# A change to a kernel

A Trainium2 kernel in raw Bass. Each change is traced through the code before it is run; then its result is given, and at the end why.

## The inputs

The reference program's inputs, by name, type and shape:

~~~text
L0_attn_x: float32 [2, 1024, 128]
L0_attn_norm_w: float32 [128]
L0_attn_Wq: float32 [128, 128]
L0_attn_Wk: float32 [128, 128]
L0_attn_Wv: float32 [128, 128]
L0_attn_Wbeta: float32 [8, 128]
L0_attn_bbeta: float32 [8]
L0_attn_Wig: float32 [8, 128]
L0_attn_big: float32 [8]
L0_attn_Wog: float32 [8, 128]
L0_attn_bog: float32 [8]
L0_attn_Wout: float32 [128, 128]
L0_attn_bout: float32 [128]
L0_ffn_wqkv: float32 [2, 128, 1536]
L0_ffn_q_scale: float32 [2, 64]
L0_ffn_k_scale: float32 [2, 64]
L0_ffn_wo: float32 [2, 512, 128]
L0_ffn_ln_g: float32 [2, 128]
L0_ffn_ln_b: float32 [2, 128]
L0_ffn_w1: float32 [2, 128, 682]
L0_ffn_b1: float32 [2, 682]
L0_ffn_w2: float32 [2, 341, 128]
L0_ffn_b2: float32 [2, 128]
L1_attn_wq: float32 [128, 128]
L1_attn_bq: float32 [128]
L1_attn_wk: float32 [128, 128]
L1_attn_bk: float32 [128]
L1_attn_wv: float32 [128, 128]
L1_attn_bv: float32 [128]
L1_attn_wo: float32 [128, 128]
L1_attn_bo: float32 [128]
L1_ffn_w1_w: float32 [512, 128]
L1_ffn_w1_s: float32 [512]
L1_ffn_w2_w: float32 [512, 128]
L1_ffn_w2_s: float32 [512]
L1_ffn_h1_w: float32 [512, 512]
L1_ffn_h1_s: float32 [512]
L1_ffn_h2_w: float32 [512, 512]
L1_ffn_h2_s: float32 [512]
L1_ffn_w3_w: float32 [128, 512]
L1_ffn_w3_s: float32 [128]
L2_attn_gamma: float32 [128]
L2_attn_beta: float32 [128]
L2_attn_W_qkv: float32 [384, 128]
L2_attn_W_out: float32 [128, 128]
L2_ffn_w_gate: float32 [352, 128]
L2_ffn_w_up: float32 [352, 128]
L2_ffn_w_down: float32 [128, 352]
L3_attn_Wq: float32 [128, 128]
L3_attn_Wk: float32 [128, 128]
L3_attn_Wv: float32 [128, 128]
L3_attn_Wo: float32 [128, 128]
L3_attn_Wb: float32 [16, 128]
L3_attn_Wfd: float32 [16, 128]
L3_attn_bfd: float32 [16]
L3_attn_Wsd: float32 [16, 128]
L3_attn_bsd: float32 [16]
L3_attn_Wg: float32 [128, 128]
L3_ffn_w1_w: float32 [512, 128]
L3_ffn_w1_s: float32 [512]
L3_ffn_w2_w: float32 [512, 128]
L3_ffn_w2_s: float32 [512]
L3_ffn_h1_w: float32 [512, 512]
L3_ffn_h1_s: float32 [512]
L3_ffn_h2_w: float32 [512, 512]
L3_ffn_h2_s: float32 [512]
L3_ffn_w3_w: float32 [128, 512]
L3_ffn_w3_s: float32 [128]
~~~

## The kernel

This version passes the check below. Parts that the changes do not touch are left out, as marked.

~~~python
from contextlib import ExitStack
import concourse.bass as bass
from concourse import mybir
ALU = mybir.AluOpType
ACT = mybir.ActivationFunctionType
AX = mybir.AxisListType
F32 = mybir.dt.float32
BF16 = mybir.dt.bfloat16
P = 128
BATCH, SEQ = 2, 1024
TOKENS = BATCH * SEQ
TILES = TOKENS // P
SEQ_TILES = SEQ // P
CHUNK = 512
CHUNKS = TOKENS // CHUNK
PER_CHUNK = CHUNK // P
BANK = 512
LA_HEADS, LA_DIM, LA_WIN = 8, 64, 64
LA_INNER = LA_HEADS * LA_DIM
GLU_HID = 341
GLU_PARTS = [(m * P, min(P, GLU_HID - m * P)) for m in range(-(-GLU_HID // P))]
# ... lines 22 to 24 left out
FA_HEADS, FA_DIM = 16, 8
# ... lines 26 to 64 left out
    at, out = 0, {}
# ... lines 66 to 71 left out
        self.handle, self.done = handle, 0
    def at(self, n):
        return self.handle, self.done + n
class Steps:
    def __init__(self, engine, tally, per_turn=0, turn=None):
        self.engine, self.tally, self.per_turn, self.made = engine, tally, per_turn, 0
# ... lines 78 to 88 left out
        sb = lambda name, shape, dt=F32: ctx.enter_context(nc.sbuf_tensor(name, shape, dt))
        self.x = sb("x", [P, TILES, P])
        self.y = sb("y", [P, TILES, P])
        self.zt = sb("zt", [P, 64 + TOKENS + 64])
        self.ident = sb("ident", [P, P])
# ... lines 94 to 99 left out
        self.areas = [sb("area_a", [P, AREA_A]), sb("area_b", [P, AREA_B])]
        self.psum = ctx.enter_context(nc.psum_tensor("psum", [P, 8, BANK], F32))
        self.mask_at = columns(MASKS)
    def sem(self, name):
        if name not in self.tallies:
            self.tallies[name] = Tally(self.ctx.enter_context(self.nc.semaphore(name)))
        return self.tallies[name]
# ... lines 107 to 109 left out
    def mask(self, name):
        at, n = self.mask_at[name]
        return self.masks[:, at:at + n]
# ... lines 113 to 122 left out
    first, last = -max(at for _, at in order), TILES - min(at for _, at in order)
    def turn(j):
        for step, at in order:
# ... lines 126 to 135 left out
def normalise_block(core, source, out, eps, evacuate=None, rms=False, only_transpose=False):
    nc, psum = core.nc, core.psum
    HALF = TILES // 2
    chain, spread_ready, done_pow, normed, turned, taken = (core.sem(n) for n in (
        "vector_chain", "spread_ready", "rstd_ready", "tile_normalised", "bank_transposed", "bank_evacuated"))
# ... lines 141 to 214 left out
    def __init__(self, core, source, out, eps, names=NAMES, begun=0, behind=0):
        self.core, self.source, self.out, self.eps = core, source, out, eps
        self.begun, self.behind = begun, behind
        (self.counted, self.merged, self.spread_ready, self.rstd_ready, self.normed, self.turned, self.taken) = (
            core.sem(n) for n in names)
# ... lines 220 to 226 left out
        core, nc = self.core, self.core.nc
# ... lines 228 to 237 left out
    def pool_root(self, pool, c):
        if c < self.begun:
            return
        core, nc = self.core, self.core.nc
        pool.wait_ge(*self.spread_ready.at(self.behind + c + 1))
        nc.gpsimd.tensor_tensor(core.rstd[:, self.span(c)], core.spread[:, self.span(c)], core.minus_half[:, self.span(c)],
                                ALU.pow).then_inc(self.rstd_ready.handle, 1)
# ... lines 245 to 247 left out
        core, nc = self.core, self.core.nc
# ... lines 249 to 256 left out
        core, nc = self.core, self.core.nc
# ... lines 258 to 266 left out
        core, nc = self.core, self.core.nc
# ... lines 268 to 270 left out
        for tally in (self.counted, self.merged, self.spread_ready, self.rstd_ready, self.normed, self.turned, self.taken):
            tally.done += CHUNKS
def tokens_product(core, weights, take, offset=0):
    nc, psum, zt = core.nc, core.psum, core.zt
    made, taken, chain = core.sem("tokens_product"), core.sem("tokens_product_taken"), core.sem("vector_chain")
# ... lines 276 to 300 left out
def add_to_x(core, bias=None, also=None):
# ... lines 302 to 311 left out
    nc, psum, zt = core.nc, core.psum, core.zt
    made, turned, chain = core.sem("rotary_product"), core.sem("rotary_taken"), core.sem("vector_chain")
# ... lines 314 to 359 left out
def ternary_ffn(core, area, four_bit=False, ending=False, ahead=False):
    nc, psum, x, zt = core.nc, core.psum, core.x, core.zt
    w = core.weights(area, TERNARY)
    up, silu, gated, hid, acted, low, scaled_up, added = (core.sem(n) for n in (
        "up_product", "silu", "gated", "hidden_product", "gelu", "out_product", "biased_queries", "added"))
    M = TF_PARTS
# ... lines 366 to 370 left out
        sb = lambda name, shape: ctx.enter_context(nc.sbuf_tensor(core.fresh(name), shape, F32))
# ... lines 372 to 513 left out
        for tally, n in ((up, HIDS), (silu, HIDS), (gated, HIDS), (hid, 2 * HIDS), (acted, 2 * HIDS), (low, CHUNKS), (scaled_up, CHUNKS),
                         (added, CHUNKS)):
            tally.done += n
def ternary_ffn_and_next_chunks(core, area):
    ternary_ffn(core, area, ahead=True)
def last_ternary_ffn(core, area):
    ternary_ffn(core, area, ending=True)
def ternary_ffn_and_four_bit_weights(core, area):
    ternary_ffn(core, area, four_bit=True)
def first_l0_ffn(core, area):
    l0_ffn(core, area, opening=True)
def l0_ffn(core, area, opening=False):
    nc, psum, x, y, zt = core.nc, core.psum, core.x, core.y, core.zt
    w = core.weights(area, L0_FFN)
    H, D, W = LA_HEADS, LA_DIM, LA_WIN
# ... lines 529 to 531 left out
     added, tables, cleared) = (
        core.sem(n) for n in (
            "qk_product", "v_product", "squared", "square_sums", "safe_square_sums", "norm_logs", "norm_guesses", "refined", "norms",
            "rotary_products", "rotary_sums", "rotated", "qk_turned", "last_keys_moved", "qk_evacuated", "scores", "tops", "shifted_scores", "probs",
            "probs_turned", "probs_evacuated", "v_evacuated", "values", "sums_inverted", "values_normed", "values_turned", "values_evacuated",
            "out_product", "added", "tables", "cleared"))
# ... lines 538 to 542 left out
    M, HALF = len(GLU_PARTS), P // 2
# ... lines 544 to 546 left out
    first = ChunkNorm(core, x, y, 1e-5, ("opening_stats", "opening_moments", "variances", "inverse_roots", "opening_normed", "x_turned",
                                         "x_taken"))
    first_bank = {0: 7, 1: 5, 2: 6, 3: 7}
    with ExitStack() as ctx:
        sb = lambda name, shape, dt=F32: ctx.enter_context(nc.sbuf_tensor(core.fresh(name), shape, dt))
# ... lines 552 to 558 left out
        qk = sb("qk", [P, 2 * H, D])
# ... lines 560 to 565 left out
        rec = sb("rec", [P, H])
# ... lines 567 to 576 left out
        qk_banks, v_bank, score_banks, prob_banks, out_bank = psum[:, 0:2, :], psum[:, 2, :], psum[:, 3:5, :], psum[:, 5:7, :], psum[:, 7, :]
# ... lines 578 to 621 left out
        def pe_qk(pe, l, n):
# ... lines 623 to 625 left out
            wq = w(f"wqkv{l}")
# ... lines 627 to 661 left out
        def pe_scores(pe, l, n):
# ... lines 663 to 669 left out
                nc.tensor.matmul(score_banks[:, s, :], core.mask("ident"),
                                 core.mask("local")[:, n * P:(n + 1) * P].unsqueeze(1).to_broadcast([P, H // 2, P]),
                                 start=True, stop=False, skip_group_check=True)
            for h in range(K):
                for a in range(2):
                    for s in range(2):
                        rows = slice(D * s, D * s + D)
# ... lines 677 to 840 left out
        def dve_norm_values(dve, l, n):
# ... lines 842 to 845 left out
            got = prob_banks[:, :, 0:H // 2 * (D + 1)].rearrange("p b (h e) -> p b h e", e=D + 1)
# ... lines 847 to 895 left out
        def pool_root(pool, l, c):
            q = l * CHUNKS + c
            pool.wait_ge(*spread_ready.at(q + 1))
            nc.gpsimd.tensor_tensor(rstd[:, c % 2], spread[:, c % 2], core.minus_half[:, 0:PER_CHUNK], ALU.pow).then_inc(rstd_ready.handle, 1)
# ... lines 900 to 939 left out
        def act_gelu(act, l, c, m):
            u, rows = c * M + m, GLU_PARTS[m][1]
# ... lines 942 to 946 left out
        def dve_gate(dve, l, c, m):
            u, rows = c * M + m, GLU_PARTS[m][1]
# ... lines 949 to 1291 left out
        for tally in shifts:
            tally.done += 32 * CHUNKS
        for tally in (qk_made, v_made, squared, summed_squares, sums, logs, guesses, norms, products, rotary_sums, rotated, qk_turned,
                      window_moved, qk_taken, scores, tops, shifted_s, probs, p_turned, p_taken, v_taken, values, recs, o_ready,
                      o_turned, o_taken, out_made, added):
            tally.done += 2 * TILES
        for tally in (up, gelus, gated):
            tally.done += 2 * UPS
        for tally in (halves, merged, spread_ready, rstd_ready, normed, turned, taken, low, fed, biased):
            tally.done += 2 * CHUNKS
        for tally in (summed, next_turned, next_taken):
            tally.done += CHUNKS
def normalise_twice(core, source, out, eps, eps_after, evacuate, once=None, on_pool=None, on_vector=None, on_sync=None):
    nc, psum = core.nc, core.psum
    HALF = TILES // 2
    chain, spread_ready, done_pow, spread_after, pow_after, normed, turned, taken = (core.sem(n) for n in (
# ... lines 1308 to 1311 left out
        after, rstd_after = (ctx.enter_context(nc.sbuf_tensor(core.fresh(n), [P, TILES], F32)) for n in ("spread_after", "rstd_after"))
# ... lines 1313 to 1376 left out
    for tally, n in ((spread_ready, 2), (done_pow, 2), (spread_after, 2), (pow_after, 2), (normed, TILES), (turned, CHUNKS), (taken, CHUNKS)):
        tally.done += n
def l0_attn(core, area):
    nc, psum, x, y, zt = core.nc, core.psum, core.x, core.y, core.zt
    H, D, G, L = GA_HEADS, GA_DIM, 2, SEQ_TILES
    R, S = H // G, 2 * GA_DIM
# ... lines 1383 to 1385 left out
    (prepared, moved, cleared, vg_made, vg_taken, sizes, gate_exps, gates_done, product, rotated, k_sums, k_taken) = (core.sem(n) for n in (
        "constants_prepared", "rows_moved", "wout_cleared", "value_gate_product", "value_gate_taken", "gate_sizes", "gate_exps", "gates_done",
        "rope_product", "rotated", "key_sums", "keys_taken"))
    (rows_made, forms, row_terms, growth, key_factors, forms_taken, exponents, decays, weighted, q_scaled, v_scaled, values, states, outputs,
     out_made, added, biased) = (core.sem(n) for n in (
        "rows_replicated", "forms", "row_terms", "growth", "key_factors", "forms_taken", "exponents", "decays", "scores_weighted",
        "queries_scaled", "values_scaled", "values", "states", "outputs", "out_product", "added", "bias_added"))
    with ExitStack() as ctx:
# ... lines 1394 to 1475 left out
        with nc.Block() as block:
# ... lines 1477 to 1486 left out
            def _(act):
                nc.scalar.add_instruction(mybir.InstLoadActFuncSet(name=nc.get_next_instruction_name(), act_func_set_id=EXP_AND_LN,
                                                                   engine=mybir.EngineType.Activation, ins=[], outs=[]))
# ... lines 1490 to 1527 left out
        rows = sb("ga_rows", [P, 2, 2, H, S])
# ... lines 1529 to 1721 left out
class Stacks:
# ... lines 1723 to 1732 left out
    def place(self, core, engine, which, b, ready=None):
        placed = core.sem(("q_parts_placed", "k_parts_placed")[which])
        to, at = (self.q, 0) if which == 0 else (self.k, self.before)
# ... lines 1736 to 1796 left out
    def placed(self, core):
        for name in ("q_parts_placed", "k_parts_placed"):
            core.sem(name).done += 16 * len(self.PARTS)
def value_tokens(core, out, weights, bias):
# ... lines 1801 to 1807 left out
    def take(g, got, link):
        to = out[:, g * PER_CHUNK:(g + 1) * PER_CHUNK, :, 0:FA_DIM]
        got = got.rearrange("p j (h d) -> p j h d", h=FA_HEADS)
# ... lines 1811 to 1816 left out
def l1_attn(core, area):
    nc, psum, x, y, zt = core.nc, core.psum, core.x, core.y, core.zt
# ... lines 1819 to 1821 left out
    GROUP, PAIRS = 32, BATCH * (FA_HEADS // 2)
# ... lines 1823 to 1836 left out
    bias_added, finished, out_turned, out_taken, out_made, added = (core.sem(n) for n in (
# ... lines 1838 to 1840 left out
    placed = (even_placed, odd_placed)
    with ExitStack() as ctx:
# ... lines 1843 to 1854 left out
        rows = sb("fa_rows", [P, 2, GROUP], BF16)
        rec = sb("fa_rec", [P, 4, 4])
# ... lines 1857 to 1870 left out
        def place(sp, g, sides=(0, 1)):
# ... lines 1872 to 1876 left out
            for which in sides:
                to = (stack_q, stack_k)[which]
# ... lines 1879 to 1966 left out
        def dve_normalise(dve, g, link):
# ... lines 1968 to 1971 left out
            got = psum[:, 6 + g % 2, :].rearrange("p (s g e) -> p s g e", s=4, g=4)
# ... lines 1973 to 1980 left out
        def out_bank(c):
# ... lines 1982 to 2006 left out
        with nc.Block() as block:
# ... lines 2008 to 2036 left out
            def _(pe):
                def product(u):
# ... lines 2039 to 2047 left out
                def value_product(c):
# ... lines 2049 to 2051 left out
                    for j in range(PER_CHUNK):
                        at = (c * PER_CHUNK + j) * P
                        nc.tensor.matmul(psum[:, 6 + c % 2, j * P:(j + 1) * P], zt[:, at:at + P], w("wv"), start=(j == 0), stop=False,
                                         skip_group_check=True)
# ... lines 2056 to 2268 left out
def l2_ffn(core, area):
    nc, psum, x, y, zt = core.nc, core.psum, core.x, core.y, core.zt
# ... lines 2271 to 2282 left out
    with ExitStack() as ctx:
# ... lines 2284 to 2300 left out
        out_bank = lambda c: psum[:, 7 - 3 * (c % 2), :]
# ... lines 2302 to 2364 left out
        def dve_hidden_round(dve, link, c, fill):
            h, own, scale = hidden[:, c % 3, :], step[:, c % 2, :], small[c % 2][1]
# ... lines 2367 to 2439 left out
        def act_take_hidden(act, c, j):
            act.wait_ge(*h_turned.at(c * PER_CHUNK + j + 1))
            if c and j == 0:
                act.wait_ge(*out_made.at(c))
            nc.scalar.copy(hidden_t[:, j, :], back_bank(j)[:, 0:BACK]).then_inc(h_taken.handle, 1)
# ... lines 2445 to 2548 left out
        for tally, n in ((centres, CHUNKS), (centred, CHUNKS - 1), (whole, CHUNKS - 1), (padded, 2), (spreads, CHUNKS), (roots, CHUNKS), (x_exps, CHUNKS), (x_steps, CHUNKS), (x_ready, CHUNKS),
                         (x_turned, CHUNKS), (x_taken, CHUNKS), (products, TILES), (silu, TILES), (gated, TILES), (exps, CHUNKS),
                         (steps, CHUNKS), (ready, CHUNKS + 1), (h_turned, TILES), (h_taken, TILES), (out_made, CHUNKS), (added, CHUNKS)):
            tally.done += n
def l2_attn(core, area):
    nc, psum, x, y, zt = core.nc, core.psum, core.x, core.y, core.zt
# ... lines 2555 to 2579 stand in the diff
        prob = sb("wa_prob", [P, 2, H, KEYS])
        prob_t = sb("wa_prob_t", [P, PAIRS, P])
# ... lines 2582 to 2588 stand in the diff
        def tiles(c):
            return range(c * PER_CHUNK, (c + 1) * PER_CHUNK)
        def group(c):
            return slice(c * PER_CHUNK, (c + 1) * PER_CHUNK)
        def dve_stats(dve, c):
            for i in tiles(c):
                last = nc.vector.bn_stats(core.stats[:, i, :], x[:, i, :])
            last.then_inc(counted.handle, 1)
            dve.wait_ge(*counted.at(c + 1))
            for i in tiles(c):
                last = nc.vector.bn_aggr(core.moments[:, i, :], core.stats[:, i, :])
            last.then_inc(merged.handle, 1)
            dve.wait_ge(*merged.at(c + 1))
            nc.vector.tensor_scalar(core.spread[:, group(c)], core.moments[:, group(c), 1], 1e-5, None, ALU.add).then_inc(spread_ready.handle, 1)
        def dve_after(dve, c, link):
            dve.wait_ge(*rstd_ready.at(c + 1))
            link(nc.vector.tensor_tensor(after[:, group(c)], core.rstd[:, group(c)], core.rstd[:, group(c)], ALU.mult))
            link(nc.vector.tensor_tensor(after[:, group(c)], after[:, group(c)], core.moments[:, group(c), 1], ALU.mult))
            nc.vector.tensor_scalar(after[:, group(c)], after[:, group(c)], 1e-5, None, ALU.add).then_inc(after_ready.handle, 1)
        def dve_normalise(dve, c):
            dve.wait_ge(*root_ready.at(c + 1))
            nc.vector.tensor_tensor(both[:, group(c)], core.rstd[:, group(c)], root_after[:, group(c)], ALU.mult).then_inc(both_ready.handle, 1)
            dve.wait_ge(*both_ready.at(c + 1))
            for i in tiles(c):
                last = nc.vector.tensor_scalar(o[:, i, :], x[:, i, :], core.moments[:, i, 0:1], both[:, i:i + 1], ALU.subtract, ALU.mult)
            last.then_inc(normed_in.handle, 1)
        def dve_keep(dve, c):
            for i in tiles(c):
                last = nc.vector.tensor_scalar(y[:, i, :], x[:, i, :], core.moments[:, i, 0:1], core.rstd[:, i:i + 1], ALU.subtract, ALU.mult)
            last.then_inc(kept.handle, 1)
            dve.wait_ge(*kept.at(2 * c + 1))
            nc.vector.tensor_tensor(x[:, group(c), :], x[:, group(c), :], y[:, group(c), :], ALU.add).then_inc(kept.handle, 1)
        def pool_root(pool, c):
            pool.wait_ge(*spread_ready.at(c + 1))
            nc.gpsimd.tensor_tensor(core.rstd[:, group(c)], core.spread[:, group(c)], core.minus_half[:, group(c)],
                                    ALU.pow).then_inc(rstd_ready.handle, 1)
        def pool_root_after(pool, c):
            pool.wait_ge(*after_ready.at(c + 1))
            nc.gpsimd.tensor_tensor(root_after[:, group(c)], after[:, group(c)], core.minus_half[:, group(c)],
                                    ALU.pow).then_inc(root_ready.handle, 1)
        def turn_in_bank(c):
            return psum[:, 4 + c % 2, :]
        def pe_turn_in(pe, c):
            pe.wait_ge(*normed_in.at(c + 1))
            if c >= 2:
                pe.wait_ge(*taken.at(c - 1))
            for j, i in enumerate(tiles(c)):
                last = nc.tensor.transpose(turn_in_bank(c)[:, j * P:(j + 1) * P], o[:, i, :], core.ident[:])
            last.then_inc(turned.handle, 1)
        def act_take_in(act, c):
# ... lines 2639 to 2669 stand in the diff
            for j, i in enumerate(tiles(c)):
                last = nc.tensor.transpose(turn_banks[:, 0, j * P:(j + 1) * P], o[:, i, :], core.ident[:])
            last.then_inc(out_turned.handle, 1)
        def act_take_out(act, c):
            act.wait_ge(*out_turned.at(c + 1))
            if c >= 2:
                act.wait_ge(*out_made.at(c - 1))
            nc.scalar.copy(o_t[:, c % 2, :], turn_banks[:, 0, :]).then_inc(out_taken.handle, 1)
        def pe_out(pe, c):
            pe.wait_ge(*out_taken.at(c + 1))
            pe.wait_ge(*p_taken.at(2 * min((c + 1) * PER_CHUNK + 2, TILES)))
            for j in range(PER_CHUNK):
                last = nc.tensor.matmul(turn_banks[:, 1, j * P:(j + 1) * P], o_t[:, c % 2, j * P:(j + 1) * P], w("wout"), start=True, stop=True)
            last.then_inc(out_made.handle, 1)
        def dve_add(dve, c):
            dve.wait_ge(*out_made.at(c + 1))
            dve.wait_ge(*kept.at(2 * c + 2))
# ... lines 2687 to 2708 stand in the diff
                pe.wait_ge(*v_taken.at(n))
            for c in range(BLOCKS):
# ... lines 2711 to 2717 stand in the diff
            pe.wait_ge(*probs.at(n + 1))
            if n:
                pe.wait_ge(*p_taken.at(2 * n))
            if n > PER_CHUNK and n % PER_CHUNK == 1:
                pe.wait_ge(*out_taken.at(n // PER_CHUNK))
            if n > PER_CHUNK and n % PER_CHUNK == 2:
                pe.wait_ge(*added.at(n // PER_CHUNK))
            for m in range(PAIRS):
                last = nc.tensor.transpose(turn_banks[:, m // 4, m % 4 * P:(m % 4 + 1) * P], prob[:, n % 2, 2 * m:2 * m + 2, :], core.ident[:])
                if m % 4 == 3:
                    last.then_inc(p_turned.handle, 1)
        def pe_values(pe, n):
            pe.wait_ge(*v_taken.at(n + 1))
            if n:
                pe.wait_ge(*normed.at(n))
            for m in range(PAIRS):
                if m % 4 == 0:
                    pe.wait_ge(*p_taken.at(2 * n + m // 4 + 1))
                for c in range(BLOCKS):
                    last = nc.tensor.matmul(out_bank[c * W:(c + 1) * W, m * E:(m + 1) * E], prob_t[:, m, c * W:(c + 1) * W],
                                            pair_v[:, n % 3, c, m, :], start=True, stop=True, skip_group_check=True, tile_position=(0, c * W))
# ... lines 2739 to 2744 left out
        def act_take_p(act, n):
            if n:
                act.wait_ge(*values.at(n))
            for half in range(2):
                act.wait_ge(*p_turned.at(2 * n + half + 1))
                nc.scalar.copy(prob_t[:, 4 * half:4 * half + 4, :], turn_banks[:, half, :].rearrange("p (m n) -> p m n", m=4)).then_inc(p_taken.handle, 1)
        def act_take_v(act, n):
# ... lines 2752 to 2754 left out
            made = v_bank.rearrange("p (c m d) -> p c m d", c=BLOCKS, d=D)
            nc.scalar.copy(pair_v[0:KEYS, n % 3, :, :, 0:D], made[0:KEYS])
            nc.scalar.copy(pair_v[KEYS:P, n % 3, :, :, D + 1:2 * D + 1], made[KEYS:P]).then_inc(v_taken.handle, 1)
        def dve_shift(dve, n):
            dve.wait_ge(*scores.at(n + 1))
            got = score_banks.rearrange("p j (g k) -> p j g k", k=KEYS)
            nc.vector.tensor_reduce(top[:, n % 2].rearrange("p (j g) -> p j g", j=4), got, AX.X, ALU.max).then_inc(tops.handle, 1)
            if n >= 2:
                dve.wait_ge(*probs.at(n - 1))
            dve.wait_ge(*tops.at(n + 1))
            nc.vector.tensor_tensor(shifted_scores[:, n % 2].rearrange("p (j g) k -> p j g k", j=4), got,
                                    top[:, n % 2].rearrange("p (j g) -> p j g", j=4).unsqueeze(3).to_broadcast([P, 4, QUADS, KEYS]),
# ... lines 2767 to 2831 stand in the diff
                        pe_turn(pe, n - 1)
                    if n + 1 < TILES:
                        pe_v(pe, n + 1)
                    if n:
                        pe_values(pe, n - 1)
# ... lines 2837 to 2840 left out
                pe_turn(pe, TILES - 1)
                pe_values(pe, TILES - 1)
                pe_turn_out(pe, CHUNKS - 1)
                pe_out(pe, CHUNKS - 1)
            @block.scalar
# ... lines 2846 to 2862 stand in the diff
                        act_take_p(act, n - 1)
                    if n + 1 < TILES:
                        act_take_v(act, n + 1)
                    act_exp(act, n)
# ... lines 2867 to 2871 left out
            def _(dve):
# ... lines 2873 to 2875 left out
                dve_after(dve, 0, link)
                dve_stats(dve, 2)
                dve_normalise(dve, 0)
                dve_after(dve, 1, link)
# ... lines 2880 to 2887 stand in the diff
                    dve_shift(dve, n)
                    if n:
                        dve_norm(dve, n - 1)
                    if n < CHUNKS:
                        dve_keep(dve, n)
                    if n > PER_CHUNK and n % PER_CHUNK == 2:
# ... lines 2894 to 2900 stand in the diff
        for tally in (counted, merged, spread_ready, rstd_ready, after_ready, root_ready, both_ready, normed_in, turned, taken, out_turned,
# ... lines 2902 to 2912 stand in the diff
    L, S, K = RA_STEP, RA_SEG, 3
    PAIRS, SLOTS = L // 2, 4
    SEGS = CHUNK // L
    (made, taken, keyed, fed, gated, set_up, faded_done, mixed, stepped, sums, sums_taken, scanned, started, read_a, read_b, added_a, added_b,
     outputs, out_made, added) = (
        core.sem(n) for n in (
            "product", "activated", "keys_taken", "gated", "biased_queries", "tables", "faded", "states", "steps", "sums_turned", "sums_taken",
            "vector_chain", "starts_set", "read", "read_second", "read_added", "read_whole", "outputs", "out_product", "added"))
    norm = ChunkNorm(core, x, y, 1e-5, begun=NEXT_CHUNKS)
    with ExitStack() as ctx:
        sb = lambda name, shape, dt=F32: ctx.enter_context(nc.sbuf_tensor(core.fresh(name), shape, dt))
        q, g = sb("ra_q", [P, TOKENS]), sb("ra_g", [P, TOKENS])
# ... lines 2925 to 2931 left out
        seg = S // BATCH
        state2 = lambda t: t.rearrange("p a k s -> p a (k s)")
        by_seq = lambda t: t.rearrange("p k (b c) -> p k b c", b=BATCH)
        def chunk(c):
            return slice(c * CHUNK, (c + 1) * CHUNK)
# ... lines 2937 to 2948 left out
        def pe_product(pe, name, c):
# ... lines 2950 to 2953 left out
            nc.tensor.matmul(psum[:, (n - 1) % 4, :], w(name), zt[:, chunk(c)], start=True, stop=True).then_inc(made.handle, 1)
# ... lines 2955 to 2960 left out
        def dve_keys(dve, c):
            dve.wait_ge(*taken.at(made_by["wv", c]))
# ... lines 2963 to 2992 left out
        def pe_sum(pe, p):
            pe.wait_ge(*faded_done.at(2 * p + 2))
            if p >= 4:
                pe.wait_ge(*sums_taken.at(p - 3))
# ... lines 2997 to 3000 left out
        def act_sum(act, p):
            act.wait_ge(*sums.at(p + 1))
            nc.scalar.copy(read[:, :, :, 2 * p:2 * p + 2].rearrange("p k s l -> p l k s"),
                           psum[:, 4 + p % 4, 0:2 * K * S].rearrange("p (l k s) -> p l k s", l=2, k=K)).then_inc(sums_taken.handle, 1)
# ... lines 3005 to 3027 left out
        def dve_gate(dve, c):
            dve.wait_ge(*taken.at(made_by["wq", c]))
            nc.vector.scalar_tensor_tensor(out=q[:, chunk(c)], in0=q[:, chunk(c)], scalar=0.5, in1=g[:, chunk(c)], op0=ALU.mult,
                                           op1=ALU.mult).then_inc(gated.handle, 1)
        def dve_output(dve, c):
            if c == 0:
                dve.wait_ge(*started.at(1))
                dve.wait_ge(*sums_taken.at(PAIRS))
# ... lines 3036 to 3209 left out
def _tables():
# ... lines 3211 to 3241 left out
    first = np.where(k < 64, off, local).astype(f)
# ... lines 3243 to 3260 left out
def _blobs(a):
# ... lines 3262 to 3275 left out
    def spaced(w, swap=False):
# ... lines 3277 to 3301 left out
    W = a["L2_attn_W_qkv"]
# ... lines 3303 to 3327 left out
~~~

## The check

Each version is built for the chip and then run in the instruction-level simulator with its race detector on. The run must end, and the outputs must be finite and agree with the reference within bounds. A version can fail by a data race, a semaphore race, a deadlock, NaN or inf, wrong values, a read of memory that it has not written, or a refusal by the build. The simulator fills memory that was never written with NaN and refuses most reads of bytes that still belong to an earlier tile.

## Change 1, to the kernel above

~~~diff
--- before.py
+++ after.py
@@ -2555,25 +2555,28 @@
     w = core.weights(area, L2_ATTN)
     H, D, T, W = FA_HEADS, FA_DIM, SEQ_TILES, WA_WIN
     BLOCKS, KEYS, ROWS, QUADS, PAIRS = P // WA_WIN, 2 * WA_WIN, 32, FA_HEADS // 4, FA_HEADS // 2
-    E = 2 * (D + 1)
+    E, FEATURES = 2 * (D + 1), 2 * CHUNKS - 1
     chain = core.sem("vector_chain")
-    (counted, merged, spread_ready, rstd_ready, after_ready, root_ready, both_ready, normed_in, turned, taken, spread_weights, spaced_made,
-     spaced_taken, kept, out_turned, out_taken, out_made, added) = (core.sem(n) for n in (
+    (counted, merged, spread_ready, rstd_ready, after_ready, root_ready, both_ready, normed_in, turned, taken, wq_made, wk_made, own_set,
+     query_rows_made, query_rows_taken, key_rows_made, key_rows_taken, rows_cleared, kept, out_turned, out_taken, out_made, added) = (core.sem(n) for n in (
         "half_stats", "moments", "spread_ready", "rstd_ready", "spread_after_ready", "rstd_after_ready", "norms", "tile_normalised",
-        "bank_transposed", "bank_evacuated", "constants_prepared", "product", "activated", "biased_queries", "sums_turned", "sums_taken",
+        "bank_transposed", "bank_evacuated", "constants_prepared", "high_part", "ones_placed", "product", "activated", "key_sums", "keys_taken",
+        "pad_cleared", "biased_queries", "sums_turned", "sums_taken",
         "out_product", "added"))
     (feature_made, feature_taken, cleared, masks_set, scores, tops, shifted_s, probs, p_turned, p_taken, v_made, v_taken, values, recs,
      normed) = (core.sem(n) for n in (
         "feature_product", "feature_taken", "cleared", "masks_set", "scores", "tops", "shifted_scores", "probs", "probs_turned", "probs_taken",
         "value_product", "values_staged", "values", "sums_inverted", "normed"))
-    spaced = [[core.sem(f"{which}_spaced_{c}") for c in range(CHUNKS)] for which in "qk"]
+    keys_placed = [core.sem(f"keys_placed_{c}") for c in range(1, CHUNKS)]
+    first_queries_placed = [core.sem(f"first_queries_placed_{c}") for c in range(1, CHUNKS)]
+    last_queries_placed = [core.sem(f"last_queries_placed_{c}") for c in range(1, CHUNKS)]
     with ExitStack() as ctx:
         sb = lambda name, shape, dt=F32: ctx.enter_context(nc.sbuf_tensor(core.fresh(name), shape, dt))
         o = sb("wa_tokens", [P, TILES, P])
         spare = L2_FFN_HELD
-        dense = [core.areas[0][:, spare + i * TOKENS:spare + (i + 1) * TOKENS] for i in range(2)]
-        q_rows = sb("wa_q_rows", [P, QUADS, BATCH, SEQ])
-        k_rows = sb("wa_k_rows", [P, QUADS, BATCH, W + SEQ])
+        dense = [core.areas[0][:, spare + i * TOKENS:spare + (i + 1) * TOKENS + i * P] for i in range(2)]
+        q_rows = sb("wa_q_rows", [P, QUADS, TILES, BLOCKS, W])
+        k_rows = sb("wa_k_rows", [P, QUADS, TILES, KEYS])
         mask = sb("wa_mask", [P, 2, KEYS], BF16)
         top = sb("wa_top", [P, 2, H])
         shifted_scores = sb("wa_shifted", [P, 2, H, KEYS])
@@ -2582,7 +2585,9 @@
         pair_v = sb("wa_pair_v", [P, 3, BLOCKS, PAIRS, E])
         rec = sb("wa_rec", [P, H])
         after, root_after, both = (sb(n, [P, TILES]) for n in ("wa_spread_after", "wa_rstd_after", "wa_rstd_both"))
-        w_spaced = sb("wa_weights_spaced", [P, 2, QUADS, 4, ROWS])
+        wq_rows = sb("wa_wq_rows", [P, P, BLOCKS])
+        wk_rows = sb("wa_wk_rows", [P, BLOCKS, P, BLOCKS])
+        own = sb("wa_own_block", [P, BLOCKS])
         o_t = sb("wa_out_turned", [P, 2, CHUNK])
         score_banks, turn_banks, out_bank, v_bank = (
             psum[:, 0:4, 0:QUADS * KEYS], psum[:, 4:6, :], psum[:, 6, 0:PAIRS * E], psum[:, 7, 0:BLOCKS * KEYS])
@@ -2639,31 +2644,60 @@
             act.wait_ge(*turned.at(c + 1))
             nc.scalar.activation(zt[:, 64 + c * CHUNK:64 + (c + 1) * CHUNK], turn_in_bank(c), ACT.Identity, bias=w("beta"),
                                  scale=w("gamma")).then_inc(taken.handle, 1)
-        def pe_spaced(pe, n):
-            which, g = n // QUADS, n % QUADS
-            if n == 0:
-                pe.wait_ge(*spread_weights.at(3))
+        def pe_query_rows(pe, g):
+            if g == 0:
+                pe.wait_ge(*wq_made.at(1))
                 pe.wait_ge(*taken.at(1))
-            if n >= 4:
-                pe.wait_ge(*spaced_taken.at(n - 3))
-            nc.tensor.matmul(psum[:, n % 4, :], w_spaced[:, which, g].rearrange("p j d -> p (j d)"), zt[:, 64:64 + CHUNK],
-                             start=True, stop=True).then_inc(spaced_made.handle, 1)
-        def act_spaced(act, n):
-            which, g = n // QUADS, n % QUADS
-            act.wait_ge(*spaced_made.at(n + 1))
-            to = k_rows[:, g, 0, W:W + CHUNK] if which else q_rows[:, g, 0, 0:CHUNK]
-            nc.scalar.copy(to, psum[:, n % 4, :]).then_inc(spaced_taken.handle, 1)
+            nc.tensor.matmul(psum[:, g, :], wq_rows[:, ROWS * g:ROWS * (g + 1), :].rearrange("p n c -> p (n c)"), zt[:, 64:64 + CHUNK],
+                             start=True, stop=True).then_inc(query_rows_made.handle, 1)
+        def pe_key_rows(pe, g):
+            if g == 0:
+                pe.wait_ge(*wk_made.at(2))
+            if g >= 2:
+                pe.wait_ge(*key_rows_taken.at(g - 1))
+            for c in range(BLOCKS):
+                at = 64 + (c - 1) * W
+                last = nc.tensor.matmul(psum[:, 6 + g % 2, 0:PER_CHUNK * KEYS], wk_rows[:, c, ROWS * g:ROWS * (g + 1), :].rearrange("p n c -> p (n c)"),
+                                        zt[:, at:at + CHUNK].rearrange("p (t k) -> p t k", k=P)[:, :, 0:KEYS], start=(c == 0), stop=(c == BLOCKS - 1))
+            last.then_inc(key_rows_made.handle, 1)
+        def dve_query_rows(dve, g):
+            dve.wait_ge(*own_set.at(1))
+            dve.wait_ge(*query_rows_made.at(g + 1))
+            nc.vector.tensor_tensor(q_rows[:, g, 0:PER_CHUNK], psum[:, g, :].rearrange("p (t c w) -> p t c w", c=BLOCKS, w=W),
+                                    own[:].unsqueeze(1).unsqueeze(3).to_broadcast([P, PER_CHUNK, BLOCKS, W]), ALU.mult).then_inc(query_rows_taken.handle, 1)
+        def act_key_rows(act, g):
+            act.wait_ge(*key_rows_made.at(g + 1))
+            nc.scalar.copy(k_rows[:, g, 0:PER_CHUNK, :], psum[:, 6 + g % 2, 0:PER_CHUNK * KEYS].rearrange("p (t k) -> p t k", k=KEYS)
+                           ).then_inc(key_rows_taken.handle, 1)
+        def feature(n):
+            c = max(1, (n + 1) // 2)
+            return c, n % 2 == 0 and n > 0, slice(c * CHUNK - W, c * CHUNK) if n == 0 else slice(c * CHUNK, (c + 1) * CHUNK)
         def pe_feature(pe, n):
-            c = 1 + n // 2
-            pe.wait_ge(*taken.at(c + 1))
-            if n >= 2:
+            c, query, at = feature(n)
+            pe.wait_ge(*taken.at(c if n == 0 else c + 1))
+            if n < 2:
+                pe.wait_ge(*key_rows_taken.at(QUADS))
+            else:
                 pe.wait_ge(*feature_taken.at(n - 1))
-            nc.tensor.matmul(psum[:, 6 + n % 2, :], w("wk" if n % 2 else "wq"), zt[:, 64 + c * CHUNK:64 + (c + 1) * CHUNK],
+            nc.tensor.matmul(psum[:, 6 + n % 2, 0:at.stop - at.start], w("wq" if query else "wk"), zt[:, 64 + at.start:64 + at.stop],
                              start=True, stop=True).then_inc(feature_made.handle, 1)
         def act_feature(act, n):
-            c = 1 + n // 2
+            c, query, at = feature(n)
             act.wait_ge(*feature_made.at(n + 1))
-            nc.scalar.copy(dense[n % 2][:, c * CHUNK:(c + 1) * CHUNK], psum[:, 6 + n % 2, :]).then_inc(feature_taken.handle, 1)
+            nc.scalar.copy(dense[0 if query else 1][:, at], psum[:, 6 + n % 2, 0:at.stop - at.start]).then_inc(feature_taken.handle, 1)
+        def spread_queries(engine, n, block, placed):
+            of = slice(n * PER_CHUNK, (n + 1) * PER_CHUNK)
+            for g in range(QUADS):
+                engine.dma_start(q_rows[block:P:BLOCKS, g, of, block, :],
+                                 dense[0][ROWS * g:ROWS * (g + 1), n * CHUNK:(n + 1) * CHUNK].rearrange(
+                                     "p (t c w) -> p t c w", c=BLOCKS, w=W)[:, :, block, :]).then_inc(placed[n - 1].handle, 16)
+        def spread_keys(engine, n, block, placed):
+            of = slice(n * PER_CHUNK, (n + 1) * PER_CHUNK)
+            at = n * CHUNK + (block - 1) * W
+            for g in range(QUADS):
+                engine.dma_start(k_rows[block:P:BLOCKS, g, of, :],
+                                 dense[1][ROWS * g:ROWS * (g + 1), at:at + CHUNK].rearrange(
+                                     "p (t k) -> p t k", k=P)[:, :, 0:KEYS]).then_inc(placed[n - 1].handle, 16)
         def pe_turn_out(pe, c):
             pe.wait_ge(*normed.at((c + 1) * PER_CHUNK))
             pe.wait_ge(*p_taken.at(2 * min((c + 1) * PER_CHUNK + 1, TILES)))
@@ -2687,22 +2721,21 @@
             nc.vector.tensor_tensor(x[:, group(c), :], turn_banks[:, 1, :].rearrange("p (j n) -> p j n", j=PER_CHUNK), x[:, group(c), :],
                                     ALU.add).then_inc(added.handle, 1)
         def pe_scores(pe, n):
-            b, t = n // T, n % T
             if n % PER_CHUNK == 0 and n:
-                for which in range(2):
-                    pe.wait_ge(*spaced[which][n // PER_CHUNK].at(16 * H))
+                c = n // PER_CHUNK - 1
+                pe.wait_ge(*keys_placed[c].at(16 * BLOCKS * QUADS))
+                pe.wait_ge(*first_queries_placed[c].at(16 * 2 * QUADS))
+                pe.wait_ge(*last_queries_placed[c].at(16 * 2 * QUADS))
             if n:
                 pe.wait_ge(*shifted_s.at(n))
             for j in range(4):
-                nc.tensor.matmul(score_banks[:, j, :], core.mask("ident"), mask[:, min(t, 1):min(t, 1) + 1, :].to_broadcast([P, QUADS, KEYS]),
+                nc.tensor.matmul(score_banks[:, j, :], core.mask("ident"), mask[:, min(n % T, 1):min(n % T, 1) + 1, :].to_broadcast([P, QUADS, KEYS]),
                                  start=True, stop=False, skip_group_check=True)
             for g in range(QUADS):
-                for c in range(BLOCKS):
-                    for j in range(4):
-                        rows, at = slice(ROWS * j, ROWS * j + D), t * P + c * W
-                        last = nc.tensor.matmul(score_banks[c * W:(c + 1) * W, j, g * KEYS:(g + 1) * KEYS], q_rows[rows, g, b, at:at + W],
-                                                k_rows[rows, g, b, at:at + KEYS], start=False, stop=True, skip_group_check=True,
-                                                tile_position=(ROWS * j, c * W))
+                for j in range(4):
+                    rows = slice(ROWS * j, ROWS * (j + 1))
+                    last = nc.tensor.matmul(score_banks[:, j, g * KEYS:(g + 1) * KEYS], q_rows[rows, g, n].rearrange("p c w -> p (c w)"),
+                                            k_rows[rows, g, n, :], start=False, stop=True, skip_group_check=True, tile_position=(ROWS * j, 0))
             last.then_inc(scores.handle, 1)
         def pe_v(pe, n):
             if n:
@@ -2711,7 +2744,7 @@
                 at = 64 + n * P + (c - 1) * W
                 for r in range(2):
                     last = nc.tensor.matmul(v_bank[r * KEYS:(r + 1) * KEYS, c * KEYS:(c + 1) * KEYS], zt[:, at:at + KEYS],
-                                            w("wv").rearrange("p (m r d) -> p m r d", r=2, d=D)[:, :, r, :], start=True, stop=True,
+                                            w("wv").rearrange("p (h r j d) -> p j h r d", h=2, r=2, j=4)[:, :, :, r, :], start=True, stop=True,
                                             skip_group_check=True, tile_position=(0, r * KEYS))
             last.then_inc(v_made.handle, 1)
         def pe_turn(pe, n):
@@ -2767,65 +2800,75 @@
                                     ALU.subtract).then_inc(shifted_s.handle, 1)
         def dve_norm(dve, n):
             dve.wait_ge(*values.at(n + 1))
-            got = out_bank.rearrange("p (h e) -> p h e", e=D + 1)
-            nc.vector.reciprocal(rec[:], got[:, :, D]).then_inc(recs.handle, 1)
+            got = out_bank.rearrange("p (j g e) -> p j g e", j=4, e=D + 1)
+            nc.vector.reciprocal(rec[:].rearrange("p (j g) -> p j g", j=4), got[:, :, :, D]).then_inc(recs.handle, 1)
             dve.wait_ge(*recs.at(n + 1))
-            nc.vector.tensor_tensor(o[:, n, :].rearrange("p (h d) -> p h d", d=D), got[:, :, 0:D],
-                                    rec[:].unsqueeze(2).to_broadcast([P, H, D]), ALU.mult).then_inc(normed.handle, 1)
+            nc.vector.tensor_tensor(o[:, n, :].rearrange("p (g j d) -> p j g d", j=4, d=D), got[:, :, :, 0:D],
+                                    rec[:].rearrange("p (j g) -> p j g", j=4).unsqueeze(3).to_broadcast([P, 4, QUADS, D]), ALU.mult).then_inc(normed.handle, 1)
         with nc.Block() as block:
             @block.gpsimd
             def _(pool):
-                nc.gpsimd.memset(w_spaced[:], 0.0).then_inc(spread_weights.handle, 1)
-                pool.wait_ge(*spread_weights.at(1))
+                nc.gpsimd.memset(wk_rows[:], 0.0).then_inc(wk_made.handle, 1)
                 pool_root(pool, 0)
-                for which, name in enumerate(("wq", "wk")):
-                    nc.gpsimd.tensor_copy(w_spaced[:, which, :, :, 0:D], w(name).rearrange("p (j g d) -> p g j d", g=QUADS, d=D)
-                                          ).then_inc(spread_weights.handle, 1)
-                    if which == 0:
+                pool.wait_ge(*wk_made.at(1))
+                for c in range(BLOCKS):
+                    last = nc.gpsimd.tensor_copy(wk_rows[:, c, :, c], w("wk"))
+                    if c == 1:
                         pool_root_after(pool, 0)
-                for c in range(1, CHUNKS):
+                    if c == 2:
+                        pool_root(pool, 1)
+                last.then_inc(wk_made.handle, 1)
+                pool_root_after(pool, 1)
+                for c in range(2, CHUNKS):
                     pool_root(pool, c)
                     pool_root_after(pool, c)
-                nc.gpsimd.memset(k_rows[:, :, :, 0:W], 0.0).then_inc(cleared.handle, 1)
                 nc.gpsimd.memset(pair_v[:], 0.0).then_inc(cleared.handle, 1)
-                pool.wait_ge(*cleared.at(2))
+                pool.wait_ge(*cleared.at(1))
                 nc.gpsimd.memset(pair_v[0:KEYS, :, :, :, D], 1.0).then_inc(cleared.handle, 1)
                 nc.gpsimd.memset(pair_v[KEYS:P, :, :, :, 2 * D + 1], 1.0).then_inc(cleared.handle, 1)
-                pool.wait_ge(*cleared.at(4))
+                pool.wait_ge(*cleared.at(3))
                 band = core.mask("band_q").rearrange("p (t k) -> p t k", k=BAND)
                 for c in range(BLOCKS):
                     rows = slice(c * W, (c + 1) * W)
                     nc.gpsimd.tensor_copy(mask[rows], band[rows, 0:2, c * W:c * W + KEYS]).then_inc(masks_set.handle, 1)
+                pool.wait_ge(*masks_set.at(BLOCKS))
+                for n in range(1, CHUNKS):
+                    nc.gpsimd.memset(q_rows[:, :, n * PER_CHUNK:(n + 1) * PER_CHUNK], 0.0).then_inc(rows_cleared.handle, 1)
+                for n in range(1, CHUNKS):
+                    pool.wait_ge(*rows_cleared.at(n))
+                    pool.wait_ge(*feature_taken.at(2 * n + 1))
+                    for block in range(2):
+                        spread_queries(pool, n, block, first_queries_placed)
             @block.sync
             def _(sp):
-                sp.wait_ge(*cleared.at(1))
-                for c in range(1, CHUNKS):
-                    b, at = c // 2, c % 2 * CHUNK
-                    for which, to in enumerate((q_rows, k_rows)):
-                        sp.wait_ge(*feature_taken.at(2 * c - 1 + which))
-                        first = at + (W if which else 0)
-                        for h in range(H):
-                            j, g = h // QUADS, h % QUADS
-                            sp.dma_start(to[ROWS * j:ROWS * j + D, g, b, first:first + CHUNK],
-                                         dense[which][D * h:D * h + D, c * CHUNK:(c + 1) * CHUNK]).then_inc(spaced[which][c].handle, 16)
+                for n in range(1, CHUNKS):
+                    sp.wait_ge(*feature_taken.at(2 * n))
+                    for block in range(BLOCKS):
+                        spread_keys(sp, n, block, keys_placed)
+                    sp.wait_ge(*rows_cleared.at(n))
+                    sp.wait_ge(*feature_taken.at(2 * n + 1))
+                    for block in range(2, BLOCKS):
+                        spread_queries(sp, n, block, last_queries_placed)
             @block.tensor
             def _(pe):
                 pe_turn_in(pe, 0)
                 pe_turn_in(pe, 1)
-                for n in range(2):
-                    pe_spaced(pe, n)
+                for g in range(QUADS):
+                    pe_query_rows(pe, g)
                 pe_turn_in(pe, 2)
-                for n in range(2, 2 * QUADS):
-                    pe_spaced(pe, n)
+                for g in range(QUADS):
+                    pe_key_rows(pe, g)
+                for n in range(3):
+                    pe_feature(pe, n)
                 pe_turn_in(pe, 3)
-                for n in range(2 * CHUNKS - 2):
+                for n in range(3, FEATURES):
                     pe_feature(pe, n)
-                pe.wait_ge(*feature_taken.at(2 * CHUNKS - 2))
+                pe.wait_ge(*feature_taken.at(FEATURES))
                 pe_v(pe, 0)
-                pe.wait_ge(*spaced_taken.at(2 * QUADS))
+                pe.wait_ge(*query_rows_taken.at(QUADS))
                 pe.wait_ge(*taken.at(CHUNKS))
                 pe.wait_ge(*masks_set.at(BLOCKS))
-                pe.wait_ge(*cleared.at(4))
+                pe.wait_ge(*cleared.at(3))
                 for n in range(TILES):
                     pe_scores(pe, n)
                     if n:
@@ -2846,17 +2889,18 @@
             def _(act):
                 nc.scalar.add_instruction(mybir.InstLoadActFuncSet(
                     name=nc.get_next_instruction_name(), act_func_set_id=EXP_AND_LN, engine=mybir.EngineType.Activation, ins=[], outs=[]))
+                nc.scalar.copy(wq_rows[:], w("wq").unsqueeze(2).to_broadcast([P, P, BLOCKS])).then_inc(wq_made.handle, 1)
                 act_take_in(act, 0)
                 act_take_in(act, 1)
-                for n in range(2):
-                    act_spaced(act, n)
                 act_take_in(act, 2)
-                for n in range(2, 2 * QUADS):
-                    act_spaced(act, n)
+                for g in range(QUADS):
+                    act_key_rows(act, g)
+                for n in range(3):
+                    act_feature(act, n)
                 act_take_in(act, 3)
-                for n in range(2 * CHUNKS - 2):
+                for n in range(3, FEATURES):
                     act_feature(act, n)
-                act.wait_ge(*cleared.at(4))
+                act.wait_ge(*cleared.at(3))
                 act_take_v(act, 0)
                 for n in range(TILES):
                     if n:
@@ -2880,8 +2924,13 @@
                 dve_stats(dve, 3)
                 dve_normalise(dve, 1)
                 dve_after(dve, 2, link)
+                nc.vector.tensor_reduce(own[:], core.ident[:].rearrange("p (n c) -> p c n", c=BLOCKS), AX.X, ALU.add).then_inc(own_set.handle, 1)
+                dve_query_rows(dve, 0)
                 dve_normalise(dve, 2)
+                dve_query_rows(dve, 1)
                 dve_after(dve, 3, link)
+                dve_query_rows(dve, 2)
+                dve_query_rows(dve, 3)
                 dve_normalise(dve, 3)
                 link.close()
                 for n in range(TILES):
@@ -2894,7 +2943,8 @@
                         dve_add(dve, n // PER_CHUNK - 1)
                 dve_norm(dve, TILES - 1)
                 dve_add(dve, CHUNKS - 1)
-        for tally, n in ((feature_made, 2 * CHUNKS - 2), (feature_taken, 2 * CHUNKS - 2), (cleared, 4), (masks_set, BLOCKS), (scores, TILES),
+        for tally, n in ((feature_made, FEATURES), (feature_taken, FEATURES), (cleared, 3), (wq_made, 1), (wk_made, 2), (own_set, 1),
+                         (query_rows_made, QUADS), (query_rows_taken, QUADS), (key_rows_made, QUADS), (key_rows_taken, QUADS), (rows_cleared, CHUNKS - 1), (masks_set, BLOCKS), (scores, TILES),
                          (tops, TILES), (shifted_s, TILES), (probs, TILES), (p_turned, 2 * TILES), (p_taken, 2 * TILES), (v_made, TILES),
                          (v_taken, TILES), (values, TILES), (recs, TILES), (normed, TILES)):
             tally.done += n
@@ -2902,11 +2952,10 @@
                       out_taken, out_made, added):
             tally.done += CHUNKS
         kept.done += 2 * CHUNKS
-        spread_weights.done += 3
-        for tally in (spaced_made, spaced_taken):
-            tally.done += 2 * QUADS
-        for tally in spaced[0][1:] + spaced[1][1:]:
-            tally.done += 16 * H
+        for tally in keys_placed:
+            tally.done += 16 * BLOCKS * QUADS
+        for tally in first_queries_placed + last_queries_placed:
+            tally.done += 16 * 2 * QUADS
 def l3_attn(core, area):
     nc, psum, x, y, zt = core.nc, core.psum, core.x, core.y, core.zt
     w = core.weights(area, L3_ATTN)
~~~

### Trace

1. The diff, hunk by hunk.
 - Names: `FEATURES = 2*CHUNKS-1 = 7`; semaphores `wq_made`, `wk_made`, `own_set`, `query_rows_*`, `key_rows_*`, `rows_cleared`, and three placed lists of 3 each.
 - Buffers: `dense[1]` gains P columns; `q_rows` is [P, 4, 16, 4, 32]; `k_rows` is [P, 4, 16, 64]; `wq_rows` [P,128,4], `wk_rows` [P,4,128,4] and `own` [P,4] replace `w_spaced`.
 - Chunk 0 rows: query products to banks 0-3, key products to banks 6-7.
 - Features, then DMAs on the sync and Pool queues.
 - `pe_scores`: K=32 matmuls, M=128. `pe_v` and `dve_norm`: head order permuted.
 - Engine programs and tallies.

2. Layout. With `WA_WIN`=32 (KEYS=64 is used as the `r*KEYS` tile, and `pair_v[0:KEYS]` pairs with `KEYS:P`), BLOCKS=4. `wq_rows[:, 32g:32g+32, :]` flattened has column 4*n'+c, so partition p of `psum[:, g]` holds feature 32g + p//4. Row group j covers partitions 32j..32j+31, hence features 32g+8j..+7, which is head 4g+j, each in four copies. `own[p,c]` reduces the identity over n at column 4n+c, giving 1 where p%4==c. So row 4d+c keeps only block c queries. Keys: `wk_rows[:, c, n, c]` is w("wk"), so row 4n+c carries the keys of block c, from shift (c-1)*W. The K=32 contraction gives feature sums only for the matching block. The algebra is right.

3. Are head orders consistent? Scores slot is (j, g) with head 4g+j, `h' = 4j+g`. Pair m holds h' = 2m, 2m+1. The wv view "(h r j d)" with h=2, r=2, j=4 has head = 8h+4r+j, that is g=2h+r. Order j, h for fixed r gives m=2j+h, and h'=4j+2h+r=2m+r. Correct. The moving AP becomes [P, 4, 2, 8] for 64 columns, matching the output width of 64; `p j h d` is not merged, and the matmul output is a 2-D [64, 64] while the moving operand is 4-D. The old one was 3-D against the same 2-D output, so a shape equality is not required between free dims; element count is 64 in both. `dve_norm` writes o at (g j d) from (j g), head 4g+j: consistent. `got[:, :, :, 0:D]` is [P,4,4,8], output `p j g d` [P,4,4,8], broadcast rec the same. The DVE patterns have partition plus three dims, which the old `dve_shift` also uses.

4. Columns of zt: block 0 of `pe_key_rows` at `at = 64-32 = 32` reads columns 32..544 as t of 128 with k 0:64. For t=0 it reads 32..95. Columns 0..63 are padding; `pe_v` reads the same range at `64+n*P-W` for n=0, c=0, so a writer exists elsewhere. For c=3, `at=64+64=128`, reading up to 128+3*128+64=576=64+512: inside chunk 0. The slice `at:at+CHUNK` = 128..640 stays inside zt. Columns 576.. are excluded. Good: only `taken>=1` is needed, and that was waited in pe_query_rows.

 At sequence start in the second batch (tile 8), block 0 keys come from `at=2*512-32=992`, the last keys of batch 0. The old code had per-batch zero pads. These rows are finite and masked by `mask[:, min(n%T,1)]` at n%T==0. At tile 0 the pad is masked likewise; whether mask index 0 blocks the first 32 keys rests on a table left out. The old pad keys were zero, scoring 0 unless masked, so a correct softmax already needed the mask. The value rows at tile 8 read zt of batch 0 in the old code too, and would be wrong without the mask. It closes.

5. PSUM banks 0-3: query products, read by DVE; `pe_scores` waits `query_rows_taken.at(4)`. Turn-in uses banks 4, 5. Key rows: banks 6,7; g>=2 waits `key_rows_taken.at(g-1)`, g=2 waits 1. Bank 6 copy 0 done. Good. The accumulation group is start at c==0, one bank each; four matmuls over 256 columns. Output is [P, 256] against moving [P,4,64].
 Features: n<2 waits all four key rows taken; n>=2 waits `feature_taken.at(n-1)`: n=2 needs bank 6 of n=0. Good. `pe_v` into bank 7 waits FEATURES. Bank 6 for out is reached later.

6. Feature indices. n=0: c=1, key, at 480..512. n=1: c=1, key, 512..1024. n=2: c=1 ((3)//2), query. n=3: c=2 key; n=4: c=2 query; n=5, 6: c=3. Sync waits `feature_taken.at(2n)`: n=1 →2, features 0 and 1 done. n=2 →4: feature 3. n=3 →6: feature 5. Queries wait 2n+1: 3 → feature 2; correct. ACT is FIFO and semaphores fire at completion.
 Key spread n=1, block 0: at=480, dense columns 480..992. Block 3, n=3: at=1536+64=1600, to 2112, inside 2048+128. The read `[:, :, 0:KEYS]` ends at 1600+384+64=2048. Nothing unwritten is read. For n=1, block 3: 576..1024. Good. dense[0] spans spare..spare+2048; dense[1] starts at spare+2048 of length 2176. Does area_a hold spare+4224 columns? AREA_A is left out. The printed lines cannot settle it.

7. DMA shape: `q_rows[block:P:BLOCKS, g, of, block, :]` has partition step 4, count 32. The Trainium skill's rule on partitions from dim 0 asks a compute engine's operand to step one row; for DMA it only forbids later dims stepping partitions. Source partitions are 32g.. with [32,4,32]. Destination [32,4,32]. Keys: [32,4,64] both. Row 4n+block from dense row 32g+n: matches step 2. Counts: keys 4 blocks*4 g =16 DMAs of 16 = `16*BLOCKS*QUADS`. Queries: each list 2*4. Exact. Each semaphore is waited only at its total.

8. Clears against DMA. `rows_cleared` per chunk n; the sync queue waits `at(n)`, and Pool's increments come from Pool instructions in order. Could memset n+1 finish before n on all cores? The Trainium skill on GPSIMD says each core serves the instructions in turn, and completion needs all eight cores, so completions stay ordered. Does the order cover chunk n? Yes, one increment per memset. Pool itself waits `at(n)` as well. DVE writes only tiles 0..3 of q_rows. k_rows of later chunks is fully written: 4 blocks × 32 rows × all g, 64 keys. Unwritten query cells are zeros. Good.

 Does `dense[0]` or `k_rows` lie over earlier data? dense overlays area 0 past `L2_FFN_HELD` as before; only the extra 128 columns of dense[1] are new, and only columns 480..2047 are accessed, so no new bytes are written.

9. Waits for Pool: `wk_made.at(1)` orders memset and copies; the copies write disjoint (c, c) columns. `wk_made` increment 2 rides on the last copy, after copies 0-2 with powers between. PE waits 2. The old w_spaced copies incremented individually. GPSIMD per-core order makes the last copy's completion follow the earlier ones. The weights w("wk") were read without a wait before too; loading lies outside.
 `mask` now waits `masks_set.at(4)` on Pool, harmless.

10. Deadlock trace. Pool: root 0, wk copies, root_after 0 at c==1, root 1 at c==2 (spread_ready 2). DVE prefix (partly unseen) has stats 0, 1, then after 0, stats 2, normalise 0 (needs root_after 0), after 1 (needs root 1). Pool proceeds root_after 1, root 2, root_after 2 (needs dve_after 2), fine. DVE then `dve_query_rows(0)` before normalise 2. It needs query_rows_made 1: PE order is turn_in 0, turn_in 1, query rows. turn_in 1 needs normalise 1, which DVE has done. taken(1) needs ACT. Key rows follow turn_in 2, needing normalise 2 and no DVE row beyond 0. turn_in 2 needs taken 1. DVE query_rows(1..3) need PE only. ACT: key rows 0-3 after take_in 2; PE key rows after turn_in 2. Features 0-2 on both need taken(2). Feature 2 needs `feature_taken.at(1)`. turn_in 3 needs normalise 3, after query rows 3. Closed.
 Pool's long memsets come after root_after 3. Pool DMA waits feature 3, 5, 7: no cycle. PE waits cleared 3, counted 1+2.

11. `own` is read by DVE after `own_set.at(1)`. `wq_rows` is written by ACT, waited by PE. tile_position (32j, 0) with M=128, K=32: output starts at partition 0. Row tiles j write different banks j (`score_banks[:, j]`), the Trainium skill's requirement for row tiles. The mask matmul with start clears whole bank j; then each g column range accumulates. The old version wrote the same bank per j. In the new one the mask matmul uses all rows over bank j: MATMULs complete in program order, and K=128 precedes.

 SBUF: q_rows 8192 floats, unchanged; k_rows drops from 4*2*1056=8448 to 4096; w_spaced 1024 becomes 512+2048+4. Net shrinks.

12. Semaphore names: `high_part`, `ones_placed`, `key_sums`, `keys_taken`, `pad_cleared`, plus nine new DMA names against eight before. Tallies advance as matched: wk_made 2, cleared 3, and `rows_cleared` 3. Duplicates inside the function: none seen among the lists. The old `spaced` used 8 semaphores, the new 9, and some reused names may be new to the kernel; the total is not visible.

13. Forecast: nothing on the page fails. The riskiest new access is the strided-partition DMA into `q_rows` over the memset zeros, closed by `wait_ge(*rows_cleared.at(n))` and by the three totals in `pe_scores`. The residue is the builder's view of the multi-dim operands and area size.

Verdict before the run: it passes the check (chance of passing: 77 in 100).

### Result

The version passed the check. It also gave the right result on a Trainium2 chip.

## Why change 1 passed

A near version failed with a data race:

~~~text
RaceCondition: Serialization hazard (Pool instruction with Q7 core 0 writing SBUF partitions 32-47 then Pool instruction with Q7 core 2 writing SBUF partitions 32-47): the earlier instruction is Pool instruction #530 and engine Pool is only synchronized with Pool instructions through #528 when the current instruction issues; two Q7 cores both reading, or both writing, the same 16 SBUF partitions at the same time can corrupt data and hang the Pool engine (seen on trn2 hardware). Make the Pool engine wait for the earlier instruction's completion before it issues the current one.
Earlier instruction:
[cut]
~~~

From that version to this one (the hunks that bear on the fault; 7 others are left out):

~~~diff
--- before.py
+++ after.py
@@ -2828,4 +2832,5 @@
                     rows = slice(c * W, (c + 1) * W)
                     nc.gpsimd.tensor_copy(mask[rows], band[rows, 0:2, c * W:c * W + KEYS]).then_inc(masks_set.handle, 1)
+                pool.wait_ge(*masks_set.at(BLOCKS))
                 for n in range(1, CHUNKS):
                     nc.gpsimd.memset(q_rows[:, :, n * PER_CHUNK:(n + 1) * PER_CHUNK], 0.0).then_inc(rows_cleared.handle, 1)
~~~

The tightest place is the Pool queue between the mask copies and the `q_rows` clears. `nc.gpsimd.tensor_copy(mask[rows], ...)` starts at partition c*W. For c = 1 that is 32, and cores are counted from the operand's start, so core 0 writes partitions 32-47. The memset of `q_rows[:, :, ...]` starts at partition 0, so there core 2 writes 32-47.

The buffers differ, but the message makes two cores both writing the same 16 partitions at once a hazard, seen on trn2. The Trainium skill's GPSIMD page says a core may begin the next instruction while others still write the last, so queue order does not close it. `pool.wait_ge(*masks_set.at(BLOCKS))` does: all four copies are complete before the first memset issues.

The near version lacks that line. Its message names core 0, then core 2, on 32-47, with Pool synchronized only through #528. Instruction #530 is likely the c = 1 copy and #528 the last `pair_v` memset, which `pool.wait_ge(*cleared.at(3))` covers. The later one is likely a `q_rows` memset; the printed text is cut before naming instructions.

The trace in hindsight. The forecast was right, but the deciding line was waved through. Step 9 says "`mask` now waits `masks_set.at(4)` on Pool, harmless"; it is the required order between core 0 and core 2 on partitions 32-47. Step 13 therefore names the wrong riskiest access: the DMA over the zeros, not the memsets after the mask copies.

Step 8's "so no new bytes are written" is false: the old code filled `dense[1]` from column 512, and feature 0 now also writes 480 to 511, inside the old view. Step 10 is loose in one place: the `wk_rows` memset, 2048 elements per partition, comes before `pool_root(pool, 0)`, so not every long Pool memset follows root_after 3; it makes no cycle.

Steps 6, 10 and 12 lean on left-out lines: `AREA_A`, the first DVE lines and the semaphore total. The pass settles those doubts for this build, as it does the operand shapes of step 3.

To carry over. When Pool instructions with different start partitions follow one another, map each Q7 core from its operand's start and check that a completion wait or an explicit drain separates any two cores both reading, or both writing, the same 16 partitions, even when the buffers differ.
